# Rescheduling of the attention pipeline's steps: V transposes, PT low halves, row tiles and the vector engine's PSUM splits

A Trainium2 kernel in raw Bass, reviewed for correctness before it was run.

## The reference

~~~python
import numpy as np
import jax
import jax.numpy as jnp
def _softmax(x, axis=-1):
    return jax.nn.softmax(x, axis=axis)
def _gelu(x):
    return jax.nn.gelu(x, approximate=True)
def _silu(x):
    return jax.nn.silu(x)
def _sigmoid(x):
    return jax.nn.sigmoid(x)
def _layernorm(x, axis=-1, eps=1e-05):
    m = jnp.mean(x, axis=axis, keepdims=True)
    v = jnp.var(x, axis=axis, keepdims=True)
    return (x - m) / jnp.sqrt(v + eps)
def _scatter_add(tgt, idx, src, axis=0):
    return tgt.at[idx].add(src)
def _segment_sum(src, seg, n):
    return jax.ops.segment_sum(src, seg, n)
kernel_name = 'mk_seq_postln_d1_jaxref_r8_f17f9a'
def setup_inputs(seed: int=0):
    np.random.seed(seed)
    _w = jnp.asarray
    def _L0_attn_setup():
        import jax, jax.numpy as jnp
        import numpy as np
        H, KV, HD, HID = (32, 8, 128, 512)
        THETA, FACTOR, HI_FF, LO_FF, ORIG_MAX = (500000.0, 8.0, 4.0, 1.0, 1024)
        def _llama3_inv_freq():
            inv = 1.0 / THETA ** (np.arange(0, HD, 2, dtype=np.float64) / HD)
            wavelen = 2.0 * np.pi / inv
            low_wl = ORIG_MAX / LO_FF
            high_wl = ORIG_MAX / HI_FF
            smooth = (ORIG_MAX / wavelen - LO_FF) / (HI_FF - LO_FF)
            scaled = np.where(wavelen > low_wl, inv / FACTOR, inv)
            mid = (wavelen <= low_wl) & (wavelen >= high_wl)
            scaled = np.where(mid, (1 - smooth) * inv / FACTOR + smooth * inv, scaled)
            return scaled.astype(np.float32)
        def _rope_cos_sin(T):
            inv = _llama3_inv_freq()
            pos = np.arange(T, dtype=np.float32)
            freqs = pos[:, None] * inv[None, :]
            emb = np.concatenate([freqs, freqs], axis=-1)
            return (jnp.asarray(np.cos(emb)), jnp.asarray(np.sin(emb)))
        def _rotate_half(x):
            x1, x2 = jnp.split(x, 2, axis=-1)
            return jnp.concatenate([-x2, x1], axis=-1)
        key = jax.random.key(seed)
        ks = jax.random.split(key, 5)
        s = 1.0 / np.sqrt(HID)
        return {'x': jax.random.normal(ks[0], (1, 256, HID), jnp.float32), 'wq': jax.random.normal(ks[1], (HID, H * HD), jnp.float32) * s, 'wk': jax.random.normal(ks[2], (HID, KV * HD), jnp.float32) * s, 'wv': jax.random.normal(ks[3], (HID, KV * HD), jnp.float32) * s, 'wo': jax.random.normal(ks[4], (H * HD, HID), jnp.float32) * s}
    _L0_attn_in = _L0_attn_setup()
    def _L0_ffn_setup():
        import jax, jax.numpy as jnp
        import numpy as np
        RMS_EPS = 1e-05
        key = jax.random.key(seed)
        k1, k2, k3, k4 = jax.random.split(key, 4)
        B, S, H, I = (1, 256, 512, 1792)
        x = jax.random.normal(k1, (B, S, H), dtype=jnp.float32)
        ln_w = jnp.ones((H,), dtype=jnp.float32)
        gate_w = jax.random.normal(k2, (I, H), dtype=jnp.float32) * 0.02
        up_w = jax.random.normal(k3, (I, H), dtype=jnp.float32) * 0.02
        down_w = jax.random.normal(k4, (H, I), dtype=jnp.float32) * 0.02
        return {'x': x, 'ln_w': ln_w, 'gate_w': gate_w, 'up_w': up_w, 'down_w': down_w}
    _L0_ffn_in = _L0_ffn_setup()
    _d = {'L0_attn_x': _L0_attn_in['x'], 'L0_attn_wq': _L0_attn_in['wq'], 'L0_attn_wk': _L0_attn_in['wk'], 'L0_attn_wv': _L0_attn_in['wv'], 'L0_attn_wo': _L0_attn_in['wo'], 'L0_ffn_ln_w': _L0_ffn_in['ln_w'], 'L0_ffn_gate_w': _L0_ffn_in['gate_w'], 'L0_ffn_up_w': _L0_ffn_in['up_w'], 'L0_ffn_down_w': _L0_ffn_in['down_w']}
    _x0 = _d['L0_attn_x']
    _d['L0_attn_x'] = jax.random.normal(jax.random.fold_in(jax.random.key(seed), 1), (1, 1024, 512), dtype=_x0.dtype)
    del _x0
    return _d
def reference(L0_attn_x, L0_attn_wq, L0_attn_wk, L0_attn_wv, L0_attn_wo, L0_ffn_ln_w, L0_ffn_gate_w, L0_ffn_up_w, L0_ffn_down_w):
    def _L0_attn_ref(x, wq, wk, wv, wo):
        import jax, jax.numpy as jnp
        import numpy as np
        H, KV, HD, HID = (32, 8, 128, 512)
        THETA, FACTOR, HI_FF, LO_FF, ORIG_MAX = (500000.0, 8.0, 4.0, 1.0, 1024)
        def _llama3_inv_freq():
            inv = 1.0 / THETA ** (np.arange(0, HD, 2, dtype=np.float64) / HD)
            wavelen = 2.0 * np.pi / inv
            low_wl = ORIG_MAX / LO_FF
            high_wl = ORIG_MAX / HI_FF
            smooth = (ORIG_MAX / wavelen - LO_FF) / (HI_FF - LO_FF)
            scaled = np.where(wavelen > low_wl, inv / FACTOR, inv)
            mid = (wavelen <= low_wl) & (wavelen >= high_wl)
            scaled = np.where(mid, (1 - smooth) * inv / FACTOR + smooth * inv, scaled)
            return scaled.astype(np.float32)
        def _rope_cos_sin(T):
            inv = _llama3_inv_freq()
            pos = np.arange(T, dtype=np.float32)
            freqs = pos[:, None] * inv[None, :]
            emb = np.concatenate([freqs, freqs], axis=-1)
            return (jnp.asarray(np.cos(emb)), jnp.asarray(np.sin(emb)))
        def _rotate_half(x):
            x1, x2 = jnp.split(x, 2, axis=-1)
            return jnp.concatenate([-x2, x1], axis=-1)
        B, T, _ = x.shape
        q = (x @ wq).reshape(B, T, H, HD).transpose(0, 2, 1, 3)
        k = (x @ wk).reshape(B, T, KV, HD).transpose(0, 2, 1, 3)
        v = (x @ wv).reshape(B, T, KV, HD).transpose(0, 2, 1, 3)
        cos, sin = _rope_cos_sin(T)
        q = q * cos + _rotate_half(q) * sin
        k = k * cos + _rotate_half(k) * sin
        rep = H // KV
        k = jnp.repeat(k, rep, axis=1)
        v = jnp.repeat(v, rep, axis=1)
        scores = jnp.einsum('bhtd,bhsd->bhts', q, k) * (1.0 / np.sqrt(HD))
        mask = jnp.tril(jnp.ones((T, T), dtype=bool))
        scores = jnp.where(mask, scores, -jnp.inf)
        att = jax.nn.softmax(scores, axis=-1)
        out = jnp.einsum('bhts,bhsd->bhtd', att, v)
        out = out.transpose(0, 2, 1, 3).reshape(B, T, H * HD)
        return out @ wo
    def _L0_ffn_ref(x, ln_w, gate_w, up_w, down_w):
        import jax, jax.numpy as jnp
        import numpy as np
        RMS_EPS = 1e-05
        var = jnp.mean(jnp.square(x), axis=-1, keepdims=True)
        nx = x * jax.lax.rsqrt(var + RMS_EPS) * ln_w
        g = jnp.einsum('bsh,ih->bsi', nx, gate_w)
        u = jnp.einsum('bsh,ih->bsi', nx, up_w)
        return jnp.einsum('bsi,hi->bsh', jax.nn.silu(g) * u, down_w)
    x = L0_attn_x
    x = _layernorm(x + _L0_attn_ref(x, L0_attn_wq, L0_attn_wk, L0_attn_wv, L0_attn_wo), axis=-1)
    x = _layernorm(x + _L0_ffn_ref(x, L0_ffn_ln_w, L0_ffn_gate_w, L0_ffn_up_w, L0_ffn_down_w), axis=-1)
    return x
_drawn_inputs = setup_inputs
def setup_inputs(seed=0):
    import zlib
    import numpy as np
    out = dict(_drawn_inputs(seed))
    spreads = {'L0_ffn_ln_w': (1.0, 0.2)}
    factors = {}
    for name, (base, spread) in spreads.items():
        noise = np.random.default_rng([zlib.crc32(name.encode()), seed]).standard_normal(out[name].shape)
        drawn = base * np.exp(spread * noise) if base else spread * noise
        out[name] = jnp.asarray(drawn.astype(out[name].dtype))
    for name, factor in factors.items():
        out[name] = (out[name] * factor).astype(out[name].dtype)
    return out
~~~

## The kernel before

This version passed the check below.

Parts that the change does not touch are left out, as marked.

~~~python
from contextlib import ExitStack
import concourse.bass as bass
from concourse import mybir
F32 = mybir.dt.float32
F32R = mybir.dt.float32r
BF16 = mybir.dt.bfloat16
ALU = mybir.AluOpType
ACT = mybir.ActivationFunctionType
AX = mybir.AxisListType
P = 128
HEADS, KV_HEADS, HD = 32, 8, 128
T, HID, INTER = 1024, 512, 1792
REP = HEADS // KV_HEADS
NT = T // P
NC = HID // P
HALF = T // 2
HT = NT // 2
GROUPS = KV_HEADS
PAIRS = INTER // (2 * P)
LN_EPS = 1e-5
RMS_EPS = 1e-5
SCALAR_TILES = NT - 1
EARLY_TILES = 2
WARM_UP = 9
MASKED = 3.0e38
QB = P // 4
PITCH = (4, 7)
UNITS = (16, 29)
SENT = ((0, 1), (2, 3), (4, 5), (6,), (7,))
ADDS_BEFORE = 2
KV_AT = {(2, 2): ("k", 0), (3, 2): ("k", 1), (3, 6): ("v", 0), (4, 2): ("v", 1)}
class Tally:
    PER = {
        "tile": REP * NT,
        "head": REP, "pt0": REP * 2, "pt1": REP * 3,
        "x": REP * 4 + 6,
        "copy": REP * 2 + 4,
# ... lines 38 to 42 left out
        "recip": REP * 2,
        "pv0": REP, "pv1": REP,
        "wq": REP, "wo": REP, "wkv": 2,
        "stats": 0,
    }
    def __init__(self):
        self.n = dict.fromkeys(self.PER, 0)
        self.marks = {}
        self.group = 0
    def __getitem__(self, kind):
        return self.n[kind] + self.PER[kind] * self.group
    def at(self, kind, local):
        return local + self.PER[kind] * self.group
    def mark(self, name, kind):
        self.marks[name] = (kind, self.n[kind])
    def marked(self, name):
        return self.at(*self.marks[name])
    def add(self, kind, count=1):
        self.n[kind] += count
    def enter(self, group):
        self.group = group
    def leave(self, iterations):
        self.group = 0
        for kind, per in self.PER.items():
            self.n[kind] += per * (iterations - 1)
        for name, (kind, local) in self.marks.items():
            self.marks[name] = (kind, local + self.PER[kind] * (iterations - 1))
def products(kind, half):
    return {"pv": HT * (half + 1), "vt": HT}.get(kind, NC)
def extras(j, i, last=False):
    heads = REP if last else 2 * REP
    if i == 0 and j + 1 < heads:
        return [("q", 0, j + 1, 0, NC)]
    if i == 5 and j + 1 < heads:
        return [("q", 1, j + 1, 0, NC)]
    if (j, i) in KV_AT and not last:
        return [KV_AT[j, i] + (REP, 0, NC)]
    if i == 3 and j > 0:
        return [("pv", 1, j - 1, 0, HT)]
    if i == 4:
        return [("pv", 1, j - 1, HT, NT)] * (j > 0) + [("vt", h, j, 0, HT) for h in range(2)] * (j % REP == 0)
    if i == 7:
        return [("pv", 0, j, 0, HT)]
    return []
def row_tiles(j, i):
    return {1: [0, 1, 2], 2: [3], 6: [4, 5], 7: [6, 7]}.get(i, []) if j > 0 else []
def finished(j, i, last=False):
    return [(kind, half, head) for kind, half, head, _, end in extras(j, i, last) if end == products(kind, half)]
HIGH_AT = ((3, 0), (5, 0), (7, 0), (0, 1), (1, 1))
LOW_AT = {0: (2, 3), 1: (4,)}
ROPE_STEPS = {"sum": 2, "high": 3, "low": 4}
def ropes_due(stage, j, i, last=False):
    def projected(ago):
        jj, ii = divmod(j * NT + i - ago, NT)
        return [unit for unit in (finished(jj, ii, last) if jj >= 0 else []) if unit[0] in "qk"]
    before = sum(len(projected(later)) for later in range(1, ROPE_STEPS[stage]))
    return [unit + (before, before + len(projected(0))) for unit in projected(ROPE_STEPS[stage])]
FIRST_HEAD = [(0, i) for i in range(NT)]
LOOP_STEPS = [(j, i) for j in range(1, REP + 1) for i in range(NT)]
LAST_STEPS = [(j, i) for j in range(1, REP) for i in range(NT)]
X_PARTS = [(0, 0, 1), (0, 1, 2), (0, 2, NC), (1, 0, 2), (1, 2, NC)]
START = [("q", 0), ("k", 0), ("q", 1), ("k", 1), ("v", 0), ("v", 1)]
def score_chunks(i):
    width = P * (i + 1)
    if width <= 512:
        return [(0, 0, width)]
    return [(0, 0, width // 2), (512, width // 2, width // 2)]
def layer_kernel(nc, x, x_t, wq, wk, wv, wo, ln_w, gate_t, up_t, down_t, cos_t, sin_t, out):
    x_v = x.rearrange("b (i p) d -> p (b i) d", p=P)
    out_v = out.rearrange("b (i p) d -> p (b i) d", p=P)
    wq_v = wq.rearrange("(c p) n -> p c n", p=P)
    wk_v = wk.rearrange("(c p) n -> p c n", p=P)
    wv_v = wv.rearrange("(c p) n -> p c n", p=P)
    ln_w_v = ln_w.rearrange("(c p) -> p c", p=P)
    x_t_v = x_t.rearrange("(c p) t -> p c t", p=P)
    gate_v = gate_t.rearrange("(c p) i -> p c i", p=P)
    up_v = up_t.rearrange("(c p) i -> p c i", p=P)
    down_v = down_t.rearrange("(n p) k -> p n k", p=P)
    with ExitStack() as ctx:
        def sb(name, shape, dt=F32):
            return ctx.enter_context(nc.sbuf_tensor(name, [P] + shape, dt))
        def sem(name):
            return ctx.enter_context(nc.semaphore(name))
# ... lines 126 to 152 left out
        def flat(tensor):
            dims = "abc"[:len(tensor.shape) - 1]
            return tensor[:] if len(dims) == 1 else tensor[:].rearrange(f"p {' '.join(dims)} -> p ({' '.join(dims)})")
        def part(tensor, at, shape):
            size = shape[0] * shape[1]
# ... lines 158 to 167 left out
        S = ctx.enter_context(nc.psum_tensor("S", [P, 2, T], F32))
        ACC = ctx.enter_context(nc.psum_tensor("ACC", [P, 4, HALF], F32))
        xbank = [[S[:, c // 2, (c % 2) * HALF:(c % 2 + 1) * HALF] for c in range(NC)],
                 [ACC[:, c] for c in range(NC)]]
        def of_tiles(tensor, tiles, key=None):
            half, first, count = tiles[0] // HT, tiles[0] % HT, len(tiles)
            units = tensor[half][:].rearrange("p a (n i) -> p a n i", i=QB)
            if key is not None:
                at = first * PITCH[half] + key
                return units[:, :, at:at + (count - 1) * PITCH[half] + 1:PITCH[half], :]
# ... lines 178 to 235 left out
        def _(sp):
# ... lines 237 to 261 left out
            def turn_over(k):
                half, tiles = SENT[k][0] // HT, SENT[k]
                cols = slice(tiles[0] % HT * PITCH[half] * QB, (tiles[-1] % HT * PITCH[half] + tiles[-1] + 1) * QB)
                for a in range(4):
                    src = turned[half][a * QB:(a + 1) * QB, :, cols]
                    sp.dma_start(PT_lo[half][:, a, cols].bitcast(F32), src).then_inc(pt_in[k], 16)
            def step(j, i, last=False):
                n.add("tile")
                for k, tiles in enumerate(SENT):
# ... lines 271 to 295 left out
            with sp.Fori(0, GROUPS - 1) as g:
                n.enter(g)
                for j, i in LOOP_STEPS:
                    if i == 1 and j in (1, 3):
                        sp.wait_ge(wo_done, g * REP + j)
                        w_v = wk_v if j == 1 else wv_v
                        sp.dma_start(wkvo_raw[:], w_v[:, :, bass.ds(g * HD + HD, HD)]).then_inc(wkv_in, 16)
                    if i == 0:
                        load_wq(g * REP + (j + 2))
                    if i == 5:
                        load_wo(g * REP + j, *((wkv_done, g * 2 + (3 + j // 2)) if j % 2 else (wo_done, g * REP + j)))
                    step(j, i)
            n.leave(GROUPS - 1)
            for j, i in LAST_STEPS:
                if i == 0 and j + 2 < REP:
                    load_wq((GROUPS - 1) * REP + j + 2)
                if i == 5:
                    load_wo((GROUPS - 1) * REP + j, wo_done, (GROUPS - 1) * REP + j)
                step(j, i, last=True)
                if (j, i) == (REP - 1, 5):
                    sp.wait_ge(pt_in[0], HEADS * 64)
# ... lines 317 to 336 left out
            for t in range(NT):
                sp.wait_ge(*((out_ready, t + 1) if t < SCALAR_TILES else (last_ready, t + 1 - SCALAR_TILES)))
                sp.dma_start(out_v[:, t, :], y[:, t, :]).then_inc(out_done, 16)
            sp.wait_ge(out_done, 16 * NT)
        @block.gpsimd
        def _(pool):
# ... lines 343 to 351 left out
            for half, begin, end in ((0, 1, 4), (0, 11, 12), (1, 5, 7)):
                nc.gpsimd.memset(turned[half][:, :, begin * QB:end * QB], 0.0).then_inc(const_done, 1)
            def split(kind, raw, hi, lo, arrived, done, both=False):
                if both:
                    pool.wait_ge(arrived, n[kind] * 16 + 16)
# ... lines 357 to 359 left out
                n.add(kind)
            def split_wq(both=False):
                split("wq", flat(wq_raw), flat(wq_hi), flat(wq_lo), wq_in, wq_done, both)
            def split_wkv(first=False, both=False):
                hi, lo = (wo_hi[:, 1], wo_lo[:, 1]) if first else (flat(wkv_hi), flat(wkv_lo))
                split("wkv", flat(wkvo_raw), hi, lo, wkv_in, wkv_done, both)
            def split_wo():
                slot = n.n["wo"] % 2
                split("wo", flat(wkvo_raw), wo_hi[:, slot], wo_lo[:, slot], wo_in, wo_done)
            def rope_sum(half, ago):
                r, cols = (n.n["rope"] - 1 - ago) % 2, slice(half * HALF, (half + 1) * HALF)
                n.add(f"rot{r}")
                pool.wait_ge(rot_in[r], n[f"rot{r}"] * 32)
                nc.gpsimd.tensor_tensor(qk_raw[:, r], qk_raw[:, r], cos_sb[:, cols], ALU.mult).then_inc(product_done, 1)
                nc.gpsimd.tensor_tensor(rope_s[:, r], rope_s[:, r], sin_sb[:, cols], ALU.mult).then_inc(product_done, 1)
                n.add("product", 2)
                pool.wait_ge(product_done, n["product"])
                nc.gpsimd.tensor_tensor(qk_raw[:, r], qk_raw[:, r], rope_s[:, r], ALU.add).then_inc(rope_sum_done, 1)
            def rope_low(hi, lo, ago=0):
                r = (n.n["rope"] - 1 - ago) % 2
                pool.wait_ge(rope_hi_done, n["rope"] - ago)
                nc.gpsimd.tensor_tensor(lo, qk_raw[:, r], hi.bitcast(F32), ALU.subtract).then_inc(rope_lo_done, 1)
            def k_half(a, slot, half):
                return a[:, bass.ds(slot, 1), half * HALF:(half + 1) * HALF].rearrange("p a b -> p (a b)")
            def qk_halves(kind, half, head, k_slot):
                if kind == "q":
                    return [a[:, half * HALF:(half + 1) * HALF] for a in (Q_hi, Q_lo)]
                return [k_half(a, k_slot, half) for a in (K_hi, K_lo)]
            def pt_low(k):
                pool.wait_ge(pt_hi_done[0], n["pt0"] + 1)
                lo, hi = of_tiles(PT_lo, SENT[k]), of_tiles(PT_hi, SENT[k])
                nc.gpsimd.tensor_tensor(lo, lo.bitcast(F32), hi.bitcast(F32), ALU.subtract).then_inc(pt_lo_done[0], 1)
                n.add("pt0")
            def step(j, i, k_slot, last=False):
                if i == 4 and not last and j in (1, 3):
                    split_wkv()
                for _, half, _, later, _ in ropes_due("sum", j, i, last):
                    rope_sum(half, later)
                for kind, half, head, later, _ in ropes_due("low", j, i, last):
                    rope_low(*qk_halves(kind, half, head, k_slot), later)
                if i == 4:
                    pt_low(0)
                if i == 7:
                    split_wo()
                if i == 6:
                    if not (last and j >= REP - 2):
                        split_wq()
                    pt_low(1)
                for kind, half, head in finished(j, i, last):
                    n.add("rope", kind in "qk")
                    n.add("copy", kind in "qkv")
            pool.wait_ge(wq_done, 1)
            n.add("wq")
            split_wkv(both=True)
            split_wkv(first=True, both=True)
            pool.wait_ge(x_done, 3)
            split_wq(both=True)
            pool.wait_ge(cos_in, 16)
            pool.wait_ge(sin_in, 16)
            pool.wait_ge(rope_lo_done, 4)
            n.add("copy", len(START))
            n.add("rope", 4)
            n.add("rot0", 2)
            n.add("rot1", 2)
            for j, i in FIRST_HEAD:
                step(j, i, 0)
            with pool.Fori(0, GROUPS - 1) as g:
                n.enter(g)
                k_slot = pool.snap((g + 1) % 2)
                for j, i in LOOP_STEPS:
                    step(j, i, k_slot)
            n.leave(GROUPS - 1)
            for j, i in LAST_STEPS:
                step(j, i, 0, last=True)
            def act_low(u, unit_no):
                pool.wait_ge(act_hi_done, unit_no)
                half, i2 = divmod(u, 2)
                cols = slice(half * HALF, (half + 1) * HALF)
                nc.gpsimd.tensor_tensor(act[1][:, i2, cols], rope_s[:, u % 2], act[0][:, i2, cols].bitcast(F32),
                                        ALU.subtract).then_inc(act_lo_done, 1)
            def weight_low(number, raw, w):
                pool.wait_ge(fw_hi_done, number + 1)
                nc.gpsimd.tensor_tensor(w[1], raw, w[0].bitcast(F32), ALU.subtract).then_inc(fw_lo_done, 1)
            def pair(p, last=False):
                for u in range(4):
                    act_low(u, p * 4 + (u + 1))
                    if u == 0:
                        weight_low(p * 3 + 2, down_raw, dT)
                if not last:
                    weight_low(p * 3 + 3, gate_raw, gT)
                    weight_low(p * 3 + 4, up_raw, uT)
            weight_low(0, gate_raw, gT)
            weight_low(1, up_raw, uT)
            with pool.Fori(0, PAIRS - 1) as p:
                pair(p)
            pair(PAIRS - 1, last=True)
        @block.scalar
        def _(act_e):
            n = Tally()
            def exponent(j, i):
# ... lines 460 to 470 left out
                n.add("tile")
            def pt_high(k, head):
                act_e.wait_ge(pt_in[k], head * 64 + 64)
                nc.scalar.activation(of_tiles(PT_hi, SENT[k]), of_tiles(PT_lo, SENT[k]).bitcast(F32),
                                     ACT.Copy).then_inc(pt_hi_done[SENT[k][0] // HT], 1)
# ... lines 476 to 479 left out
            def rope_high(hi, ago=0, summed=qk_raw):
                act_e.wait_ge(rope_sum_done, n["rope"] - ago)
                nc.scalar.activation(hi, summed[:, (n.n["rope"] - 1 - ago) % 2], ACT.Copy).then_inc(rope_hi_done, 1)
            def copy_out(kind, half, start=False):
                act_e.wait_ge(x_done, n["x"] + 1)
                dst, src = qk_raw[:, n.n["rope"] % 2], ACC[:, n.n["x"] % 2 * 2]
                if kind == "v":
                    dst = V_stage[:, half * HALF:(half + 1) * HALF].rearrange("p (k i b) -> p k b i", k=HT, b=4)
                    src = src.rearrange("p (k b i) -> p k b i", k=HT, b=4)
                if kind in "qk" and n.n["rope"] >= 2:
                    act_e.wait_ge(rope_sum_done if start else rope_lo_done, n["rope"] - 1)
                nc.scalar.activation(dst, src, ACT.Copy,
                                     scale=-1.0 if kind == "q" else 1.0).then_inc(copy_done, 1)
                n.add("rope", kind in "qk")
                n.add("x")
            def split_high(kind, half):
                act_e.wait_ge(x_done, n["x"] + 1)
                bank = n.n["x"] % 2 * 2
                if kind == "pv":
                    dst, src = by_query(O_hi, half), by_block(bank)
                else:
                    dst, src = V_hi[:, half * HT:(half + 1) * HT, :].rearrange("p a b -> p (a b)"), ACC[:, bank]
                nc.scalar.activation(dst, src, ACT.Copy).then_inc(split_hi_done, 1)
                n.add("x")
            def step(j, i, k_slot, last=False):
                if not (last and (j, i) == LAST_STEPS[-1]):
                    exponent(j + (i + 1) // NT, (i + 1) % NT)
                for kind, half, head in finished(j, i, last):
                    if kind in "qkv":
                        copy_out(kind, half)
                    else:
                        split_high(kind, half)
                for k, (step_of, ago) in enumerate(HIGH_AT):
                    if i == step_of and j >= ago:
                        pt_high(k, n["head"] - ago)
                if i == 3 and not last and j in (1, 3):
                    weight_hi("wkv", flat(wkv_hi), flat(wkvo_raw), wkv_in)
                if i == 7:
# ... lines 518 to 521 left out
                for kind, half, head, _, later in ropes_due("high", j, i, last):
# ... lines 523 to 525 left out
                    rope_high(hi, later)
            def xT_high(half, count, banks, scale=False):
                for c in range(NC):
                    act_e.wait_ge(xt_done, count + c + 1)
                    nc.scalar.activation(xT_hi[:, c, half * HALF:(half + 1) * HALF], banks[c], ACT.Copy,
                                         scale=ln_w_sb[:, c:c + 1] if scale else 1.0).then_inc(xt_hi_done, 1)
            act_e.wait_ge(wq_in, 16)
            nc.scalar.activation(wq_hi[:], wq_raw[:], ACT.Copy).then_inc(w_hi_done, 1)
# ... lines 534 to 583 left out
            def act_high(p, u):
# ... lines 585 to 587 left out
                nc.scalar.activation(act[0][:, i2, cols], rope_s[:, u % 2], ACT.Copy).then_inc(act_hi_done, 1)
            def pair(p, first=False, last=False):
                for u in range(4):
                    silu(p, u)
# ... lines 592 to 594 left out
                    if u == 0:
                        if not first:
                            act_e.wait_ge(y_done, p * NT + y_base)
                        weight_high(p, 2)
                if not last:
                    weight_high(p + 1, 0)
                    weight_high(p + 1, 1)
# ... lines 602 to 606 left out
            layer_deviation(0)
            split_high("pv", 1)
            rms_deviation(0)
            weight_high(0, 0)
            weight_high(0, 1)
            act_e.wait_ge(ln_w_in, 16)
            xT_high(0, 0, xbank[0], scale=True)
            layer_deviation(1)
            rms_deviation(1)
            pair(0, first=True)
            with act_e.Fori(1, PAIRS - 1) as p:
                pair(p)
            pair(PAIRS - 1, last=True)
            def normalise(t):
                act_e.wait_ge(shift_done, t + 1)
# ... lines 622 to 629 left out
        def _(dve):
# ... lines 631 to 645 left out
            def turn(i, tile):
# ... lines 647 to 650 left out
                nc.vector.transpose(dst.rearrange("p b (r i) -> p r b i", i=QB),
                                    src.rearrange("p (r b i) -> p r b i", b=4, i=QB)).then_inc(turn_done, 1)
            def pt_low(k):
                dve.wait_ge(pt_hi_done[1], n["pt1"] + 1)
                lo, hi = of_tiles(PT_lo, SENT[k]), of_tiles(PT_hi, SENT[k])
                nc.vector.tensor_tensor(lo, lo.bitcast(F32), hi.bitcast(F32), ALU.subtract).then_inc(pt_lo_done[1], 1)
                n.add("pt1")
            def start_low(k):
                dve.wait_ge(rope_hi_done, k + 1)
                kind, half = START[k]
                cols = slice(half * HALF, (half + 1) * HALF)
                hi, lo = [a[:, cols] for a in (Q_hi, Q_lo)] if kind == "q" else [a[:, 0, cols] for a in (K_hi, K_lo)]
                nc.vector.tensor_tensor(lo, start_c[:, k % 2], hi.bitcast(F32), ALU.subtract).then_inc(rope_lo_done, 1)
            def start_rope(k, meanwhile=None):
# ... lines 665 to 669 left out
                nc.vector.tensor_tensor(start_c[:, r], qk_raw[:, r], cos_sb[:, cols], ALU.mult).then_inc(start_product_done, 1)
                if k >= 1:
                    start_low(k - 1)
                if meanwhile:
                    meanwhile()
                dve.wait_ge(rot_in[r], (k // 2 + 1) * 32)
                nc.vector.tensor_tensor(rope_s[:, r], rope_s[:, r], sin_sb[:, cols], ALU.mult).then_inc(start_product_done, 1)
                dve.wait_ge(start_product_done, 2 * k + 2)
                nc.vector.tensor_tensor(start_c[:, r], start_c[:, r], rope_s[:, r], ALU.add).then_inc(rope_sum_done, 1)
            def split_low(kind, half, head):
                dve.wait_ge(split_hi_done, n["split"] + 1)
                bank = n.n["x"] % 2 * 2
                if kind == "pv":
                    (hi, lo), src = [by_query(a, half) for a in (O_hi, O_lo)], by_block(bank)
                else:
                    hi, lo = [a[:, half * HT:(half + 1) * HT, :].rearrange("p a b -> p (a b)") for a in (V_hi, V_lo)]
                    src = ACC[:, bank]
                nc.vector.tensor_tensor(lo, src, hi.bitcast(F32), ALU.subtract).then_inc(split_done, 1)
                n.add("x")
                n.add("split")
                if kind == "pv":
                    reciprocals(head, half)
            def reciprocals(head, half):
                rows = slice(half * HT, (half + 1) * HT)
                nc.vector.reciprocal(row_rcp[:, head % 2, rows], row_sum[:, head % 2, rows]).then_inc(rcp_done, 1)
                n.add("recip")
            def add_rows(t, head):
                dve.wait_ge(y_done, n["y"] + 1)
                dve.wait_ge(rcp_done, n["recip"])
                nc.vector.scalar_tensor_tensor(out=y[:, t, :], in0=ACC[:, 1 + n.n["y"] % 2 * 2],
                                               scalar=row_rcp[:, head % 2, t:t + 1], in1=y[:, t, :],
                                               op0=ALU.mult, op1=ALU.add).then_inc(y_free, 1)
                n.add("y")
            def step(j, i, last=False):
                tile = n.n["tile"] - 1
                if not (last and (j, i) == LAST_STEPS[-1]):
                    maximum((i + 1) % NT)
                turn(i, tile)
                for k in LOW_AT.get(i, ()) if j > 0 else ():
                    pt_low(k)
                for kind, half, head in finished(j, i, last):
                    if kind in ("pv", "vt"):
                        split_low(kind, half, head)
                    else:
                        n.add("x")
                for t in row_tiles(j, i):
                    add_rows(t, j - 1)
            nc.vector.memset(eps_ln[:], LN_EPS).then_inc(eps_done, 1)
            dve.wait_ge(w_hi_done, 1)
            nc.vector.tensor_tensor(wq_lo[:], wq_raw[:], wq_hi[:].bitcast(F32), ALU.subtract).then_inc(wq_done, 1)
            for half in range(2):
                for c in range(NC):
                    dve.wait_ge(xt_hi_done, half * NC + c + 1)
                    cols = slice(half * HALF, (half + 1) * HALF)
                    nc.vector.tensor_tensor(xT_lo[:, c, cols], xT_raw[:, c, cols], xT_hi[:, c, cols].bitcast(F32),
                                            ALU.subtract).then_inc(xt_lo_done, 1)
            dve.wait_ge(const_done, 8)
            dve.wait_ge(cos_in, 16)
            dve.wait_ge(sin_in, 16)
            for k in range(3):
                start_rope(k)
            start_rope(3, meanwhile=lambda: maximum(0))
            start_low(3)
            dve.wait_ge(copy_done, len(START))
            nc.vector.memset(eps_rms[:], RMS_EPS).then_inc(y_free, ADDS_BEFORE)
            n.add("x", len(START))
            for j, i in FIRST_HEAD:
                step(j, i)
            dve.wait_ge(x_in, 16)
            with dve.Fori(0, GROUPS - 1) as g:
                n.enter(g)
                for j, i in LOOP_STEPS:
                    step(j, i)
            n.leave(GROUPS - 1)
            for j, i in LAST_STEPS:
                step(j, i, last=True)
            def product(p, u, first=False):
                dve.wait_ge(silu_done, p * 4 + (u + 1))
                if u >= 2 or not first:
                    dve.wait_ge(act_lo_done, p * 4 + (u - 1))
                nc.vector.tensor_tensor(rope_s[:, u % 2], S[:, u % 2, HALF:2 * HALF], qk_raw[:, u % 2],
# ... lines 751 to 756 left out
                    product(p, u)
                for t in range(NT):
                    down_add(p, t)
            def statistics(t, rows_done):
                dve.wait_ge(y_free, rows_done + ADDS_BEFORE)
                nc.vector.bn_stats(stats[:, t, :], y[:, t, :]).then_inc(stats_done, 1)
            def aggregate(t):
                n.add("stats")
                dve.wait_ge(stats_done, n["stats"])
                nc.vector.bn_aggr(mean_var[:, t, :], stats[:, t, :]).then_inc(var_done, 1)
            def variances(ts, rows_done):
                for t in ts:
                    statistics(t, rows_done)
                for t in ts:
                    aggregate(t)
            def inverses(turn, cols):
                dve.wait_ge(std_done, turn)
                nc.vector.reciprocal(inv_spread[:, cols], spread[:, cols]).then_inc(inv_done, 1)
                dve.wait_ge(inv_done, turn)
            def layer_norm(t):
                return nc.vector.tensor_scalar(y[:, t, :], y[:, t, :], mean_var[:, t, 0:1], inv_spread[:, t:t + 1],
                                               ALU.subtract, ALU.mult)
            def rms_norm(t):
                nc.vector.tensor_scalar(nx[t], y[:, t, :], inv_spread[:, t:t + 1], None, ALU.mult).then_inc(nx_done, 1)
            def xT_low(half):
                for c in range(NC):
                    dve.wait_ge(xt_hi_done, (2 + half) * NC + c + 1)
                    cols = slice(half * HALF, (half + 1) * HALF)
                    nc.vector.scalar_tensor_tensor(out=xT_lo[:, c, cols], in0=xbank[half][c], scalar=ln_w_sb[:, c:c + 1],
                                                   in1=xT_hi[:, c, cols].bitcast(F32), op0=ALU.mult,
                                                   op1=ALU.subtract).then_inc(xt_lo_done, 1)
            tiles = [range(HT), range(HT, NT)]
            cols = [slice(0, HT), slice(HT, NT)]
            dve.wait_ge(ln_w_in, 16)
            for t in tiles[0]:
                add_rows(t, REP - 1)
            variances(tiles[0], n["y"])
            for k in (2, 3, 4):
                pt_low(k)
            inverses(1, cols[0])
            for t in tiles[0]:
                if t == 2:
                    split_low("pv", 1, REP - 1)
                layer_norm(t).then_inc(ln_done, 1)
            for t in (4, 5):
                add_rows(t, REP - 1)
            inverses(2, cols[0])
            for t in tiles[0]:
                rms_norm(t)
            for t in (6, 7):
                add_rows(t, REP - 1)
            y_base = n["y"]
            xT_low(0)
            variances(tiles[1], y_base)
            inverses(3, cols[1])
            for t in tiles[1]:
                layer_norm(t).then_inc(ln_done, 1)
            inverses(4, cols[1])
            for t in tiles[1]:
                rms_norm(t)
            product(0, 0, first=True)
            xT_low(1)
            for u in range(1, 4):
                product(0, u, first=True)
            for t in range(NT):
                down_add(0, t)
            with dve.Fori(1, PAIRS - 1) as p:
# ... lines 824 to 827 left out
            def finish(t):
                dve.wait_ge(inv_done, 5 + t)
                if t < SCALAR_TILES:
                    nc.vector.scalar_tensor_tensor(out=shift[:, t:t + 1], in0=mean_var[:, t, 0:1], scalar=-1.0,
                                                   in1=inv_spread[:, t:t + 1], op0=ALU.mult, op1=ALU.mult).then_inc(shift_done, 1)
                else:
                    layer_norm(t).then_inc(last_ready, 1)
            for u in range(3):
                product(PAIRS - 1, u)
            early = range(EARLY_TILES)
            for t in range(NT):
# ... lines 839 to 841 left out
                if t > EARLY_TILES:
                    for done in early if t == EARLY_TILES + 1 else [t - 2]:
                        finish(done)
                if t > 0:
                    aggregate(t - 1)
                statistics(t, y_base + (PAIRS - 1) * NT + t + 1)
                if t >= EARLY_TILES:
                    for done in early if t == EARLY_TILES else [t - 1]:
                        inverse(done)
            aggregate(NT - 1)
# ... lines 852 to 855 left out
        def _(pe):
            n = Tally()
            def product(dst, a, b, start, stop):
                nc.tensor.matmul(dst, a[0], b[0], start=start, stop=False)
                nc.tensor.matmul(dst, a[0], b[1], start=False, stop=False)
                return nc.tensor.matmul(dst, a[1], b[0], start=False, stop=stop)
            def scores(j, i, k_slot):
                slot = n.n["tile"] % 2
# ... lines 864 to 868 left out
                for col, key, width in score_chunks(i):
                    dst = S[:, slot, col:col + width]
                    k = [a[:, bass.ds(k_slot, 1), key:key + width].rearrange("p a b -> p (a b)") for a in (K_hi, K_lo)]
                    nc.tensor.matmul(dst, q[0], k[0], start=True, stop=False)
                    nc.tensor.matmul(dst, q[0], k[1], start=False, stop=False)
                    last = nc.tensor.matmul(dst, q[1], k[0], start=False, stop=True)
                last.then_inc(score_done, 1)
                n.add("tile")
            def other(kind, half, head, begin, end, start=False):
                bank = n.n["x"] % 2 * 2
                acc, count = ACC[:, bank], products(kind, half)
                if begin == 0 and ("bank", bank) in n.marks:
                    pe.wait_ge(copy_done if n.marks["bank", bank][0] == "copy" else split_done, n.marked(("bank", bank)))
                if begin == 0 and kind in "qkv":
                    if kind == "q":
                        pe.wait_ge(wq_done, n["wq"] + 1)
                    else:
                        pe.wait_ge(wkv_done, n["wkv"] + 1)
                for k in range(begin, end):
                    if start and kind == "q":
                        pe.wait_ge(xt_lo_done, half * NC + k + 1)
                    if kind in "qkv":
                        w = (wq_hi, wq_lo) if kind == "q" else (wkv_hi, wkv_lo)
                        if start and kind == "v":
                            w = [a[:, 1].rearrange("p (c n) -> p c n", n=HD) for a in (wo_hi, wo_lo)]
                        cols = slice(half * HALF, (half + 1) * HALF)
                        last = product(acc, [a[:, k, :] for a in w], [a[:, k, cols] for a in (xT_hi, xT_lo)],
                                       k == 0, k == count - 1)
                    if kind == "vt":
                        key = (half * HT + k) * P
                        last = nc.tensor.transpose(acc[:, k * P:(k + 1) * P], V_stage[:, key:key + P], ident[:])
                    if kind == "pv":
                        first = max(0, k - HT * half)
                        if k == 0:
                            pe.wait_ge(pt_lo_done[half], (n[f"pv{half}"] + 1) * (2 + half))
                        pts = [of_tiles(pt, range(half * HT + first, half * HT + HT), k) for pt in (PT_hi, PT_lo)]
                        last = product(acc.rearrange("p (a u i) -> p a u i", a=4, i=QB)[:, :, first:, :],
# ... lines 906 to 921 left out
            def rows(t):
                if t % HT == 0:
                    pe.wait_ge(split_done, n.marked(("pv", t // HT)))
                pe.wait_ge(wo_done, n["wo"] + 1)
                pe.wait_ge(y_free, n["y"] + (ADDS_BEFORE - 1))
                cols, slot = slice(t * P, (t + 1) * P), n.n["wo"] % 2
                o, w = (O_hi[:, cols], O_lo[:, cols]), (wo_hi[:, slot], wo_lo[:, slot])
                product(ACC[:, 1 + n.n["y"] % 2 * 2], o, w, True, True).then_inc(y_done, 1)
                n.add("y")
                n.add("wo", t == NT - 1)
            def step(j, i, slots, last=False):
                if not (last and (j, i) == LAST_STEPS[-1]):
                    following = j + (i + 1) // NT
# ... lines 935 to 948 left out
            for _ in range(WARM_UP):
                nc.tensor.matmul(ACC[:, 1, 0:P], ident[:], ident[:], start=True, stop=True).then_inc(warm_done, 1)
            pe.wait_ge(warm_done, WARM_UP)
            for u, (kind, half) in enumerate(START):
# ... lines 953 to 964 left out
            for j, i in LAST_STEPS:
                step(j, i, ((GROUPS - 1) % 2, 0), last=True)
            def gate_up(p, u, first=False):
                half, i2 = divmod(u, 2)
                if u >= 2 or not first:
# ... lines 970 to 1035 left out
_INS = ['L0_attn_x', 'L0_attn_wq', 'L0_attn_wk', 'L0_attn_wv', 'L0_attn_wo',
        'L0_ffn_ln_w', 'L0_ffn_gate_w', 'L0_ffn_up_w', 'L0_ffn_down_w']
def kernel(**inputs):
# ... lines 1039 to 1052 left out
    for name, a in arrays.items():
        args.append(nc.dram_tensor(name, a.shape, mybir.dt.from_np(a.dtype), kind="ExternalInput").ap())
    args.append(nc.dram_tensor("out_0_dram", (1, T, HID), F32, kind="ExternalOutput").ap())
# ... lines 1056 to 1059 left out
~~~

## The change

The change rebalances the eight steps of each head so that in-order engines spend less time waiting on each other. The V transposes move from step 4 to step 5, behind the second query projection. The PT low halves are spread over more steps on the vector engine and start earlier on GpSimd, and the row tiles go two to a step. The vector engine subtracts the low half of each `pv` and `vt` product one step after PE produces it, so the scalar engine's high half should already be there.

~~~diff
--- before.py
+++ after.py
@@ -72,25 +72,25 @@
 def extras(j, i, last=False):
     heads = REP if last else 2 * REP
     if i == 0 and j + 1 < heads:
         return [("q", 0, j + 1, 0, NC)]
-    if i == 5 and j + 1 < heads:
-        return [("q", 1, j + 1, 0, NC)]
+    if i == 5:
+        return [("q", 1, j + 1, 0, NC)] * (j + 1 < heads) + [("vt", h, j, 0, HT) for h in range(2)] * (j % REP == 0)
     if (j, i) in KV_AT and not last:
         return [KV_AT[j, i] + (REP, 0, NC)]
     if i == 3 and j > 0:
         return [("pv", 1, j - 1, 0, HT)]
     if i == 4:
-        return [("pv", 1, j - 1, HT, NT)] * (j > 0) + [("vt", h, j, 0, HT) for h in range(2)] * (j % REP == 0)
+        return [("pv", 1, j - 1, HT, NT)] * (j > 0)
     if i == 7:
         return [("pv", 0, j, 0, HT)]
     return []
 def row_tiles(j, i):
-    return {1: [0, 1, 2], 2: [3], 6: [4, 5], 7: [6, 7]}.get(i, []) if j > 0 else []
+    return {1: [0, 1], 2: [2, 3], 6: [4, 5], 7: [6, 7]}.get(i, []) if j > 0 else []
 def finished(j, i, last=False):
     return [(kind, half, head) for kind, half, head, _, end in extras(j, i, last) if end == products(kind, half)]
 HIGH_AT = ((3, 0), (5, 0), (7, 0), (0, 1), (1, 1))
-LOW_AT = {0: (2, 3), 1: (4,)}
+LOW_AT = {0: (2,), 1: (3,), 2: (4,)}
 ROPE_STEPS = {"sum": 2, "high": 3, "low": 4}
 def ropes_due(stage, j, i, last=False):
     def projected(ago):
         jj, ii = divmod(j * NT + i - ago, NT)
@@ -390,22 +390,20 @@
                 lo, hi = of_tiles(PT_lo, SENT[k]), of_tiles(PT_hi, SENT[k])
                 nc.gpsimd.tensor_tensor(lo, lo.bitcast(F32), hi.bitcast(F32), ALU.subtract).then_inc(pt_lo_done[0], 1)
                 n.add("pt0")
             def step(j, i, k_slot, last=False):
+                if i in (4, 5):
+                    pt_low(i - 4)
                 if i == 4 and not last and j in (1, 3):
                     split_wkv()
                 for _, half, _, later, _ in ropes_due("sum", j, i, last):
                     rope_sum(half, later)
                 for kind, half, head, later, _ in ropes_due("low", j, i, last):
                     rope_low(*qk_halves(kind, half, head, k_slot), later)
-                if i == 4:
-                    pt_low(0)
+                if i == 6 and not (last and j >= REP - 2):
+                    split_wq()
                 if i == 7:
                     split_wo()
-                if i == 6:
-                    if not (last and j >= REP - 2):
-                        split_wq()
-                    pt_low(1)
                 for kind, half, head in finished(j, i, last):
                     n.add("rope", kind in "qk")
                     n.add("copy", kind in "qkv")
             pool.wait_ge(wq_done, 1)
@@ -699,20 +697,22 @@
                 nc.vector.scalar_tensor_tensor(out=y[:, t, :], in0=ACC[:, 1 + n.n["y"] % 2 * 2],
                                                scalar=row_rcp[:, head % 2, t:t + 1], in1=y[:, t, :],
                                                op0=ALU.mult, op1=ALU.add).then_inc(y_free, 1)
                 n.add("y")
+            def splits(j, i, last=False):
+                for kind, half, head in finished(j, i, last) if j >= 0 else ():
+                    if kind in ("pv", "vt"):
+                        split_low(kind, half, head)
+                    else:
+                        n.add("x")
             def step(j, i, last=False):
                 tile = n.n["tile"] - 1
                 if not (last and (j, i) == LAST_STEPS[-1]):
                     maximum((i + 1) % NT)
                 turn(i, tile)
                 for k in LOW_AT.get(i, ()) if j > 0 else ():
                     pt_low(k)
-                for kind, half, head in finished(j, i, last):
-                    if kind in ("pv", "vt"):
-                        split_low(kind, half, head)
-                    else:
-                        n.add("x")
+                splits(*((j, i - 1) if i else (j - 1, NT - 1)), last)
                 for t in row_tiles(j, i):
                     add_rows(t, j - 1)
             nc.vector.memset(eps_ln[:], LN_EPS).then_inc(eps_done, 1)
             dve.wait_ge(w_hi_done, 1)
@@ -786,8 +786,9 @@
                                                    in1=xT_hi[:, c, cols].bitcast(F32), op0=ALU.mult,
                                                    op1=ALU.subtract).then_inc(xt_lo_done, 1)
             tiles = [range(HT), range(HT, NT)]
             cols = [slice(0, HT), slice(HT, NT)]
+            splits(*LAST_STEPS[-1], last=True)
             dve.wait_ge(ln_w_in, 16)
             for t in tiles[0]:
                 add_rows(t, REP - 1)
             variances(tiles[0], n["y"])
~~~

## The check

The check is the build for the chip, then a run in the instruction-level simulator with its race detector on. The run must end, and the outputs must be finite and agree with the reference within bounds. The ways it can end:

A. it passes
B. a data race: two accesses to the same memory (SBUF, PSUM or DRAM) that nothing orders, a PSUM bank conflict among them
C. a semaphore race: a wait that different increments can meet, or an increment or clear that is not ordered with a wait and can change what the wait sees
D. deadlock or hang: instructions wait on each other for ever, whether the build finds the cycle, the simulator stops, or the run times out
E. NaN or inf turns up in an output or on the way
F. wrong values: finite, but they differ from the reference by more than the check allows
G. a read of memory that was never written or still holds another tile's data, or an access out of bounds
H. the build refuses the kernel: no space, an operand or instruction that the hardware rules do not allow, or a check of the builder such as low-precision accumulation
I. the chip stops the program with an error

## The review, before the run

The riskiest part is the new order of x products. Banks alternate by `n.n["x"] % 2 * 2`, and some orderings exist only through the bank wait.

**FIRST_HEAD order.** START uses indices 0..5, with v0 on bank 0 and v1 on bank 2. Next come q0 (6, bank 0), q1 (7, bank 2), vt0 (8, bank 0), vt1 (9, bank 2) and pv0 (10, bank 0).
- q1 waits for v1's copy and q0 waited for v0's. `V_stage` is therefore complete before either transpose in PE order.
- vt0 waits for q0's copy and vt1 for q1's copy.
- pv0 now waits only for vt0's split; its bank wait used to cover vt1. With `products("pv", 0)` = 4 it reads only keys 0..3, which are vt0's half.
- pv1 needs vt1. The q0 at (1,0), index 11, is on bank 2 and waits for vt1's split before pv1 starts at (1,3).

**Loop, j = 4.** The order is q0 b', v1 b, pv1 b', q1 b, vt0 b', vt1 b, pv0 b'.
- q1 waits for v1's copy, vt0 for pv1's split, vt1 for q1's copy and pv0 for vt0's split.
- `V_hi` and `V_lo` are rewritten only after vt's `x_done`, which follows the old group's pv1 in PE order.

**Marks across `Fori`.** Before the loop, bank 0 holds (split, 3) and bank 2 holds (split, 2). One trip makes 8 pv and 2 vt splits, giving 13 and 12, the same marks shifted by 10. The x count per trip is 22, which is even, so parity holds.

**Delayed splits on DVE.** Step (1,0) handles (0,7), a pv0, and step (4,7) handles (4,6). The next trip's (1,0) stands for (4,7), also a pv0. Per-trip counts of x, split and recip are unchanged, and head parity holds because REP is 4. `j >= 0` covers the first step. `splits(*LAST_STEPS[-1], last=True)` flushes the last pv0 before the tail's `add_rows`.

**Reciprocals.**
- Half 0 is made at (j+1,0) and read at (j+1,1). Half 1 is made at (j+1,5) and read at (j+1,6). `rcp_done >= n["recip"]` orders both.
- `row_sum` is rewritten two heads later, behind a later DVE maximum.

**PE rows.** `rows(0)` at step 1 needs the split from DVE step 0, and `rows(4)` at step 6 needs the one from step 5. Tiles 2 and 3 at step 2 need the adds of tiles 0 and 1, made in DVE step 1. `y_free` arithmetic is unchanged, with two banks and `ADDS_BEFORE` = 2.

**PT low halves.**
- DVE does k = 2, 3, 4 at steps 0, 1, 2. The scalar engine's high halves are at steps 7, 0, 1, each one step earlier, and pv1 waits at step 3. The total is 84 + 9 + 3 = 96 = 32·3.
- GpSimd does k = 0 and 1 at steps 4 and 5; the high halves are at 3 and 5. The count stays two per head.

**Deadlock at (4,5).**
- PE's vt0 waits for DVE (4,5), which needs score 6 (PE, ahead of the products) and the scalar split from (4,4).
- vt1 waits for the scalar copy of q1, which needs DVE's maximum 6 and a rope low from GpSimd (4,1).
- GpSimd `pt_low(1)` waits for the scalar `pt_high(1)` behind the vt splits. Nothing on that path needs GpSimd step 5.
- At (2,5) the copy of q1 needs the rope low of GpSimd (2,4). That now follows `pt_low(0)`, which needs only scalar step 3.

No cycle appears.

**PSUM.** `split_low` still follows `split_hi_done`, and PE reuses a pv or vt bank only after `split_done`. Late DVE reads therefore delay PE but do not collide with it.

**Numerics and shapes.** The operations and the order of additions into `y` are the same. No new buffers or operands appear.

The least trusted place is the moved `vt` pair, whose orderings rest on bank parity. The omitted SP waits that free PT, and the omitted PE step body, are second.

Chances: A 88%, B 4%, C 1%, D 4%, E 0.5%, F 1.5%, G 0.5%, H 0.3%, I 0.2%.
Forecast: A.

## The result

The version passed the check.

## An earlier try

An earlier version of this change deadlocked:

~~~text
DeadlockException: Deadlock detected!
simulate(): machine quiescent with 15 timeline(s) still parked — deadlock:
  core 0 I-1518: parked on SemWait { wait: SyncWait { sync_type: semaphore, id: 139, ant_name: Some("x_done"), wait_mode: sem_ge_reg, wait_value: None, wait_reg: Some("Activation_tmp_1515") }, receive_overhead_ns: 8 }
  core 0 I-1520: parked on DeviceAcquire { device: Engine { engine: Activation, component: WAIT_STAGE }, role: OTHER, parts: DeviceParts { mask: 65535, mode: 0 } }
  core 0 I-2410: parked on SemWait { wait: SyncWait { sync_type: semaphore, id: 125, ant_name: Some("score_done"), wait_mode: sem_ge_reg, wait_value: None, wait_reg: Some("DVE_tmp_2407") }, receive_overhead_ns: 11 }
  core 0 I-373: parked on SemWait { wait: SyncWait { sync_type: semaphore, id: 128, ant_name: Some("turn_done"), wait_mode: sem_ge_reg, wait_value: None, wait_reg: Some("SP_tmp_370") }, receive_overhead_ns: 0 }
  core 0 I-4033: parked on DeviceAcquire { device: Engine { engine: PE, component: WAIT_STAGE }, role: OTHER, parts: DeviceParts { mask: 65535, mode: 0 } }
[cut]
~~~

From that version to this one:

~~~diff
--- before.py
+++ after.py
@@ -67,26 +67,26 @@
             self.n[kind] += per * (iterations - 1)
         for name, (kind, local) in self.marks.items():
             self.marks[name] = (kind, local + self.PER[kind] * (iterations - 1))
 def products(kind, half):
     return {"pv": HT * (half + 1), "vt": HT}.get(kind, NC)
 def extras(j, i, last=False):
     heads = REP if last else 2 * REP
     if i == 0 and j + 1 < heads:
         return [("q", 0, j + 1, 0, NC)]
-    if i == 5 and j + 1 < heads:
-        return [("q", 1, j + 1, 0, NC)]
+    if i == 5:
+        return [("q", 1, j + 1, 0, NC)] * (j + 1 < heads) + [("vt", h, j, 0, HT) for h in range(2)] * (j % REP == 0)
     if (j, i) in KV_AT and not last:
         return [KV_AT[j, i] + (REP, 0, NC)]
     if i == 3 and j > 0:
         return [("pv", 1, j - 1, 0, HT)]
     if i == 4:
-        return [("pv", 1, j - 1, HT, NT)] * (j > 0) + [("vt", h, j, 0, HT) for h in range(2)] * (j % REP == 0)
+        return [("pv", 1, j - 1, HT, NT)] * (j > 0)
     if i == 7:
         return [("pv", 0, j, 0, HT)]
     return []
 def row_tiles(j, i):
     return {1: [0, 1], 2: [2, 3], 6: [4, 5], 7: [6, 7]}.get(i, []) if j > 0 else []
 def finished(j, i, last=False):
     return [(kind, half, head) for kind, half, head, _, end in extras(j, i, last) if end == products(kind, half)]
 HIGH_AT = ((3, 0), (5, 0), (7, 0), (0, 1), (1, 1))
 LOW_AT = {0: (2,), 1: (3,), 2: (4,)}
~~~

## Which parts matter

Each of these was run through the same check:

- the change without its part at lines 76 to 77 (from `if i == 5 and j + 1 < heads:`) of the kernel before: read memory that it had not written, or went out of bounds ("RuntimeError: Attempt to read data for sbuf tensor V_hi (id: 19) accessed memory that's uninitialized")
- the change without its part at lines 83 to 88 (from `return [("pv", 1, j - 1, HT, NT)] * (j > 0) + [("vt", h, j, 0, HT) for`) of the kernel before: deadlocked ("DeadlockException: Deadlock detected! / simulate(): machine quiescent with 15 timeline(s) still parked — deadlock: /   core 0 I-1522: parked on SemWait { wait: SyncWait { sync_type: semaphore, id: 139, ant_name: Some("x_done"), wait_mode: sem_ge_reg, wait_value: None, wait_reg: Some("Activation_tmp_1519") }, receive_overhead_ns: 8 }")
- the change without its part at lines 92 to 92 (from `LOW_AT = {0: (2, 3), 1: (4,)}`) of the kernel before: passed the check

## Why

The risk is a cycle made by the lag. DVE now handles a product's split one step late: `splits(*((j, i - 1) if i else (j - 1, NT - 1)), last)` runs after `maximum((i + 1) % NT)`. PE may reuse a bank only after `split_done` or `copy_done` of the product that last used it, and banks alternate by `n.n["x"] % 2 * 2`. So a product must not reuse a bank whose split product finished in the same PE step.

**The earlier try breaks that rule.**
- It has the same splits, `row_tiles` and `LOW_AT`, but the transposes follow `pv` half 1 at step 4. At (4,4) the order is q0 on b (4,0), v1 on b' (4,2), pv1 on b, vt0 on b', vt1 on b.
- PE order: scores 5, end of pv1, vt0, vt1, then in step 5 scores 6.
- DVE order: step (4,4) with nothing to split, because pv1 is unfinished at (4,3); then in step (4,5) maximum 6, and after it pv1's split.
- In PE, vt1 waits for pv1's split. In DVE that split stands behind maximum 6. In PE, scores 6 stand behind vt1.
- The dump agrees: DVE is parked on `score_done`, Activation on `x_done`, and PE's wait stage is taken. The register waits fit a `Fori` body, and j = 4 occurs only there.

**The version that passed.**
- At (4,5) the order is scores 6, q1 on b', vt0 on b, vt1 on b'.
- vt0 waits for pv1's split in DVE (4,5). That split needs maximum 6, whose scores PE has already issued.
- vt1 reuses q1's bank, which the scalar engine frees by `copy_done` without the lag.
- pv0 at (4,7) needs vt0's split from DVE (4,6), and the next q0 needs vt1's. Both are earlier steps.

PE's step body is left out. That scores precede the products is suggested by `following = j + (i + 1) // NT`, set first in the step, and follows from the old version. There, vt1 waited for a split behind maximum 5 in the same step, and it passed.

**Data order after the move.** q1's bank wait at (4,5) covers v1's copy, so `V_stage` is full before either transpose. pv0 reads keys 0 to 3, which are vt0's half. The q0 that follows waits for vt1's split before pv1 reads keys 4 to 7.

**Small slips that would break it (not run).**
- With the transposes before q1 in the step 5 list, q1 would land on vt0's bank. That split comes in DVE step 6, behind maximum 7, whose scores follow q1 in PE: a hang, in the first head too.
- Without `splits(*LAST_STEPS[-1], last=True)`, the last pv0 is never split, and PE's rows that wait for its `split_done` would hang.
- With GpSimd's `pt_low(1)` ahead of step 4's rope work, at j = 2 it would wait for scalar step 5. There q1's copy waits for the rope low of q0 (2,0), which GpSimd makes later in step (2,4).

**Runs with a part left out.**
- Without the step 5 line no transpose remains, and `V_hi` is read unwritten.
- Without the hunk at lines 83 to 88 the transposes run at steps 4 and 5, and it deadlocks, with Activation again parked on `x_done`. That run also restores the old `row_tiles` and doubles the transposes, so it isolates less than the earlier try.
- With the old `LOW_AT` it passes, so that part is not needed for correctness.

**Not settled.** No run isolates the GpSimd reordering, the lag or the flush. None tests `row_tiles` alone. The dump is cut before it shows which semaphore PE waits on.

## On a chip

The pass shows order and values, not that the rebalanced steps are faster. The Trainium skill's SBUF page says a Vector instruction with two SBUF inputs contends with a GpSimd instruction that reads SBUF, so a moved `pt_low` subtraction on the vector engine may hold up GpSimd's SBUF reads, or wait for them, for a time on a chip; nothing shown measures that.

## The review in hindsight

The forecast was right, and the deciding step was the trace at (4,5): vt0 waits for DVE (4,5), which needs score 6, issued by PE "ahead of the products", while vt1's bank wait is for the scalar copy of q1. That is the arrangement by which this version differs from the deadlocked try, and the review named the moved `vt` pair as the place of least trust.

One real gap is that "ahead of the products" was stated without support, though PE's step body is left out. The passing version before the change supports it: its vt1 waited for a pv1 split that stood behind maximum 5 in the same DVE step, so scores 5 had to come first on PE.

The review also did not derive the general condition, that a lagged split's bank must not be reused within the same PE step. Testing the old step 4 position against the new lag would have shown why the transposes had to move.

## What to carry to other kernels

When a consumer's release of a buffer is delayed by a pipeline step, list the producer's uses of each bank in program order and find every reuse inside the step that filled it. If the delayed release stands behind a wait for work the producer issues only later, the engines lock, as the earlier try did. Moving the extra products to a step where each reused bank is freed by an undelayed engine, or by a delayed release whose own wait the producer has already met, can remove the cycle, as it did here. When a part is moved between two places in the code, check that it runs exactly once; the run without the new place read `V_hi` unwritten.
